# A change to a kernel

A Trainium2 kernel in raw Bass. Each change is traced through the code before it is run; then its result is given, and at the end why.

## The inputs

From the reference program:

~~~python
kernel_name = 'mk_adaln_d1_jaxref_r8_2eb056'
~~~

The reference program's inputs, by name, type and shape:

~~~text
L0_attn_x: float32 [2, 1024, 128]
L0_attn_W_dq: float32 [128, 32]
L0_attn_W_uq: float32 [32, 128]
L0_attn_W_dkv: float32 [128, 32]
L0_attn_W_uk: float32 [32, 128]
L0_attn_W_uv: float32 [32, 128]
L0_attn_W_o: float32 [128, 128]
L0_ffn_Wr1: float32 [128, 32]
L0_ffn_br1: float32 [32]
L0_ffn_Wr2: float32 [32, 8]
L0_ffn_br2: float32 [8]
L0_ffn_Ws1: float32 [128, 512]
L0_ffn_bs1: float32 [512]
L0_ffn_Ws2: float32 [512, 128]
L0_ffn_bs2: float32 [128]
L0_ffn_We1: float32 [8, 128, 512]
L0_ffn_be1: float32 [8, 512]
L0_ffn_We2: float32 [8, 512, 128]
L0_ffn_be2: float32 [8, 128]
L0_c: float32 [2, 128]
L0_wmod: float32 [128, 768]
~~~

## The kernel

This version passes the check below. Parts that the changes do not touch are left out, as marked.

~~~python
from contextlib import ExitStack
import concourse.bass as bass
from concourse import mybir
ALU = mybir.AluOpType
ACT = mybir.ActivationFunctionType
AX_X = mybir.AxisListType.X
F32 = mybir.dt.float32
BF16 = mybir.dt.bfloat16
U32 = mybir.dt.uint32
I32 = mybir.dt.int32
P = 128
LOWEST = -3.0e38
ONES2 = 1.0019378662109375
EPS = 1e-5
# ... lines 15 to 21 stand in the diff
NBUF = 5
def max_units():
    out = []
    for c in range(2):
        for i in range(4 * c, 4 * c + 4):
            w = P * (i - 4 * c + 1)
            n = HALF // w if w < 384 else 1
            if c:
                out += [(c, i, h, 1, 0, HALF, False, 0) for h in range(HQ)]
            out += [(c, i, h, n, HALF * c, w, True, c) for h in range(0, HQ, n)]
    return out
def score_units():
    out = []
    for c in range(2):
        for j in range(4 * c + 4):
            q0 = max(HALF * c, P * j)
            w = HALF * (c + 1) - q0
            n = HALF // w if w < 384 else 1
            out += [(c, j, h, n, q0, w, P * j == q0) for h in range(0, HQ, n)]
    return out
MAXU = max_units()
SCORE = score_units()
NM = len(MAXU)
NU = len(SCORE)
GROUPS = [(c, j) for c in range(2) for j in range(4 * c + 4)]
NG = len(GROUPS)
LAST_MAX = [max(k for k, m in enumerate(MAXU) if m[0] == c) for c in range(2)]
FIRST_SCORE = [min(k for k, u in enumerate(SCORE) if u[0] == c) for c in range(2)]
# ... lines 50 to 57 stand in the diff
def attention_order(tasks):
    order = []
    maxes = [(t, k) for t in range(tasks) for k in range(NM)]
    turns = []
    outs = []
    group = 0
    def turn_due():
        for x in turns:
            x[0] -= 1
        while turns and turns[0][0] <= 0:
            order.append(("turn", *turns.pop(0)[1]))
    def next_max():
        turn_due()
        if maxes:
            t, k = maxes.pop(0)
            order.append(("max", t, k))
            if k in LAST_MAX:
                turns.append([SPLIT, (t, LAST_MAX.index(k))])
    for _ in range(AHEAD):
# ... lines 77 to 83 stand in the diff
            if group % NG in LAST_GROUP:
                outs.append((g + OUT, (group // NG, LAST_GROUP.index(group % NG))))
            group += 1
        while outs and outs[0][0] <= g:
            order.append(("out", *outs.pop(0)[1]))
    while group < tasks * NG:
        order.append(("weigh", group // NG, group % NG))
        if group % NG in LAST_GROUP:
            outs.append((0, (group // NG, LAST_GROUP.index(group % NG))))
        group += 1
    order += [("out", *x) for _, x in outs]
    return order
def adaln_layer(nc, x, cT, wmod, wdqT, wdkvT, wuq, wuk, wuv, wo, wr1, br1, wr2, br2,
                ws1, ws2, bs2, we1, we2, be2, b1T, out):
    B, S, C = x.shape
    assert (B, S, C) == (2, 1024, 128)
    NT = B * S // P
    NE = we1.shape[0]
    FF = ws1.shape[1]
    NF = FF // P
    NQ = 16 // HQ
    T = B * NQ
    ORDER = attention_order(T)
    AUX = [x for x in ORDER if x[0] in ("max", "turn", "out")]
    PLACE = {x: a for a, x in enumerate(AUX)}
    RING = 3
    NLOAD = 21
# ... lines 111 to 117 left out
    with ExitStack() as ctx:
        def sb(name, shape, dt):
            return ctx.enter_context(nc.sbuf_tensor(name, shape, dt))
        def sem(name):
            return ctx.enter_context(nc.semaphore(name))
        sc = ctx.enter_context(nc.psum_tensor("sc", [P, RING, 512], F32))
        mx = ctx.enter_context(nc.psum_tensor("mx", [P, RING, 512], F32))
        oacc = ctx.enter_context(nc.psum_tensor("oacc", [P, 2, 512], F32))
        aux = mx[:, 1:3, :]
        bank = [sc[:, 0, :], sc[:, 1, :], sc[:, 2, :], mx[:, 0, :]]
        x_sb = sb("x_sb", [P, NT, C], F32)
        cT_sb = sb("cT_sb", [P, B], F32)
        cs = sb("cs", [P, B], F32)
        csB = sb("csB", [P, B, P], F32)
        wmod_sb = sb("wmod_sb", [P, 6 * C], F32)
        wd_sb = sb("wd_sb", [32, 2, C], F32)
        wu_sb = sb("wu_sb", [32, 3, C], F32)
        wo_sb = sb("wo_sb", [P, C], F32)
# ... lines 136 to 142 left out
        after = sb("after", [P, HQ, P], BF16)
        later = sb("later", [P, HQ, P], BF16)
        iota8 = sb("iota8", [P, NE], F32)
        wqkv = sb("wqkv", [P, 3, C], F32)
        modT = sb("modT", [P, 6, B], F32)
        scl = sb("scl", [P, 2, B], F32)
        gB = sb("gB", [P, 2, B, C], F32)
        wog = sb("wog", [P, B, C], F32)
# ... lines 151 to 156 left out
        hT = sb("hT", [P, NT * P], F32)
        parts = sb("parts", [P, 2, 3, NT * P], BF16)
        valt = sb("valt", [P, NT, C], F32)
        S3 = sb("S3", [P, 3, 2, HQ * S], BF16)
        vb = sb("vb", [P, 2, 8, HQ, VW], F32)
        pr = sb("pr", [P, NBUF, HQ, HALF], F32)
        mxp = sb("mxp", [P, 2, 2, HQ, 4], F32)
        negm = sb("negm", [P, 2, HQ * 4], F32)
        negr = sb("negr", [P, 2, HQ * 4], F32)
        gsgn, gabs = (pr[:, 0, k, 0:2 * B * C].rearrange("p (k b c) -> p k b c", k=2, b=B) for k in range(2))
        neg3 = sb("neg3", [P, 2, 3, HQ * 4], BF16)
        negT = sb("negT", [3 * HQ * 4, 2, P], BF16)
        osb = sb("osb", [P, 2, 512], F32)
        r1 = osb
# ... lines 171 to 176 stand in the diff
        free = parts[:, :, :, :].rearrange("p a b n -> p (a b n)")
        yk = free[:, 0:4 * NT * C].bitcast(F32).rearrange("p (k n c) -> p k n c", k=2, c=C)
        onehot = free[:, 8192:8192 + 2 * NT * P].rearrange("p (k n b) -> p k n b", k=2, n=NT)
        late = S3[:, 2, :, :].rearrange("p a n -> p (a n)").bitcast(F32)
        acc = late[:, 0:NT * C].rearrange("p (n c) -> p n c", c=C)
        yst = late[:, 2048:2048 + ROWS * C].rearrange("p (n c) -> p n c", c=C)
        xrow = late[:, 3072:3072 + FREE * C].rearrange("p (n c) -> p n c", c=C)
        xTg = late[:, 3584:3584 + 2 * C].rearrange("p (n c) -> p n c", c=C)
        yout = attn
        wT = valt[0:NE + 1, :, :].rearrange("p n c -> p (n c)")
        rows = free[:, 0:2 * NT * C].bitcast(F32).rearrange("p (n c) -> p n c", n=NT)
# ... lines 188 to 190 left out
        wcur = vb[:, :, :, :, :].rearrange("p a j h c -> p a (j h c)")
        hid = pr[:, 4, 0:2, :]
        h2T = hT
        r1T = sb("r1T", [33, NT * P], F32)
# ... lines 195 to 216 left out
        spare = pr[:, 2, :, :]
        isgt = spare[:, 0, 0:NE * NT].rearrange("p (e n) -> p e n", e=NE)
        tiles_e = sb("tiles_e", [P, NE], F32)
        before = spare[:, 0, 128:128 + NE * NE].rearrange("p (a e) -> p a e", e=NE)
# ... lines 221 to 226 left out
        place1 = spare[:, 3, 0:NT * NE].rearrange("p (n e) -> p n e", e=NE)
        posf = sb("posf", [P, 2, NT], F32)
        posi = sb("posi", [P, 2, NT], I32)
        icur = sb("icur", [P, FREE], I32)
# ... lines 231 to 245 stand in the diff
            xn2_ready x2T_ready h2T_ready rt_ready r1T_ready lg_ready ge_ready gx_ready gp_ready wgt_ready wt_ready
            wT_ready up_ready silu_done dn_ready acc_done y_ready wog_ready
            passed_v passed_s passed_p""".split()
        s = {n: sem(n) for n in names}
        x_in = [s["x_in0"], s["x_in1"]]
        parts_out = [s["parts_out0"], s["parts_out1"]]
        s_in = [s[f"s_in{k}"] for k in range(3)]
        rows_in = [s[f"rows_in{k}"] for k in range(FREE)]
# ... lines 254 to 261 stand in the diff
        def _(sp):
# ... lines 263 to 312 stand in the diff
            for f in range(NF):
                sp.dma_start(weights[:, :, FF + C * f:FF + C * f + C],
                             we2.rearrange("e (f p) c -> f p e c", p=P)[f]).then_inc(s["ew_in"], 16)
            sp.wait_ge(s["h2_ready"], 1)
            sp.dma_start(hd.rearrange("(n p) c -> p n c", p=P), rows).then_inc(s["h2_out"], 16)
            G = ROWS // 2
            with sp.Fori(0, ROUTED // ROWS) as u:
                for k in range(2):
                    sp.wait_ge(s["y_done"], G * (2 * u + k) + G + 2)
                    sp.sem_inc(s["passed_s"], 1)
                    sp.dma_start(yd.rearrange("(n p) c -> p n c", p=P)[:, bass.ds(ROWS * u + G * k, G), :],
                                 yst[:, G * k:G * k + G, :]).then_inc(y_stored[k], 16)
            yv = out.rearrange("b (n p) c -> p (b n) c", p=P)
            for g in range(4):
                sp.wait_ge(s["y_ready"], g + 1)
                sp.dma_start(yv[:, 4 * g:4 * g + 4, :], yout[:, 4 * g:4 * g + 4, :]).then_inc(s["y_out"], 16)
            sp.wait_ge(s["y_out"], 64)
        @block.gpsimd
        def _(pool):
            link = [0]
            def chained(ins):
                link[0] += 1
                ins.then_inc(s["chain_p"], 1)
                pool.wait_ge(s["chain_p"], link[0])
# ... lines 337 to 339 left out
            pool.tensor_copy(identb[:, :], ident[:, :]).then_inc(s["const_ready"], 1)
            chained(pool.memset(after[:, :, :], 0.0))
            pool.affine_select(out=after[:, :, :], in_=after[:, :, :], compare_op=ALU.is_ge, fill=LOWEST,
                               base=0, pattern=[[0, HQ], [1, P]], channel_multiplier=-1).then_inc(s["const_ready"], 1)
            chained(pool.memset(later[:, :, :], 0.0))
            pool.affine_select(out=later[:, :, :], in_=later[:, :, :], compare_op=ALU.is_ge, fill=LOWEST,
                               base=0, pattern=[[0, HQ], [-1, P]], channel_multiplier=1).then_inc(s["const_ready"], 1)
# ... lines 347 to 371 stand in the diff
            chained(pool.memset(upper[:, :], 1.0))
            chained(pool.affine_select(out=upper[:, :], in_=upper[:, :], compare_op=ALU.is_ge, fill=0.0,
                                       base=-1, pattern=[[1, P]], channel_multiplier=-1))
            chained(pool.memset(lower[:, :, :], 1.0))
            chained(pool.affine_select(out=lower[:, :, :], in_=lower[:, :, :], compare_op=ALU.is_ge, fill=0.0,
# ... lines 377 to 390 left out
            def values(t):
                _, b, u = place_of(t)
                pool.wait_ge(s["v_done"], 2 * b + 2)
                if t >= 2:
                    pool.wait_ge(s["pv_done"], NG * (t - 1))
                src = valt[:, 8 * b:8 * b + 8, HQ * DK * u:HQ * DK * u + HQ * DK]
                pool.tensor_copy(vb[:, t % 2, :, :, 0:DK],
                                 src.rearrange("p j (h d) -> p j h d", h=HQ)).then_inc(s["vb_ready"], 1)
# ... lines 399 to 403 left out
            pool.tensor_scalar(tiledp, tiled, pnum[:, 0:1], None, ALU.mult).then_inc(s["tiled_ready"], 1)
            pool.wait_ge(s["tiled_ready"], 2)
            pool.tensor_tensor(tiledn, tiled, num[:, 0:NT].unsqueeze(1).unsqueeze(3).broadcast_to([P, 2, NT, ROUTED]),
                               ALU.mult).then_inc(s["tiled_ready"], 1)
            def gather_tile(i, j):
                pool.wait_ge(s["xt_ready"], i + 1)
                pool.sem_inc(s["passed_p"], 1)
                pool.tensor_copy(icur[:, j:j + 1], inv[:, bass.ds(i, 1)]).then_inc(s["idx_ready"], 1)
                pool.wait_ge(s["idx_ready"], i + 1)
                pool.sem_inc(s["passed_p"], 1)
# ... lines 414 to 416 left out
            pool.wait_ge(s["h2_out"], 16)
# ... lines 418 to 423 left out
                for k in range(2):
                    pool.indirect_dma_start(yk[:, k, n, :], None, yd,
                                            bass.IndirectOffsetOnAxis(ap=posi[:, k, n:n + 1], axis=0)
                                            ).then_inc(yk_in[n // 4], 16)
# ... lines 428 to 438 stand in the diff
            def h_out(g):
                act.wait_ge(s["xT_ready"], g + 1)
                if g == 0:
                    act.wait_ge(s["mod_done"], 1)
                act.activation(hT[:, 512 * g:512 * g + 512], bank[g % 2], ACT.Identity,
                               bias=modT[:, 0, g // 2:g // 2 + 1],
                               scale=scl[:, 0, g // 2:g // 2 + 1]).then_inc(s["hT_ready"], 1)
            def hi(n):
                b, kq, half = QK[n]
                act.wait_ge(s["qk_ready"], n + 1)
                act.activation(parts[:, kq, 0, b * S + 512 * half:b * S + 512 * half + 512], qk_bank[n % 3],
                               ACT.Copy).then_inc(s["hi_ready"], 1)
            def mid(n):
                b, kq, half = QK[n]
                act.wait_ge(s["r1_ready"], n + 1)
                act.activation(parts[:, kq, 1, b * S + 512 * half:b * S + 512 * half + 512], r1[:, n % 2, :],
                               ACT.Copy).then_inc(s["mid_ready"], 1)
# ... lines 456 to 474 stand in the diff
                group = NG * t + GROUPS.index((c, j))
                if h == 0 and group >= NBUF:
                    act.wait_ge(s["pv_done"], group - NBUF + 1)
                act.wait_ge(s["score_ready"], g + 1)
                src = sc[:, g % RING, 0:n * w].rearrange("p (h n) -> p h n", h=n)
                at = q0 - HALF * c
                act.activation(pr[:, group % NBUF, h:h + n, at:at + w], src, ACT.Exp,
                               scale=float(DK) ** -0.5).then_inc(s["exp_done"], 1)
            def o_out(t, c):
                act.wait_ge(s["pv_done"], NG * t + LAST_GROUP[c] + 1)
                if t >= 1:
                    act.wait_ge(s["aux_ready"], PLACE["out", t - 1, c] + 1)
                act.activation(osb[:, c, :], oacc[:, c, :], ACT.Copy).then_inc(s["o_done"], 1)
            weighed = []
            for kind, t, k in ORDER:
# ... lines 490 to 498 left out
            for g in range(4):
# ... lines 500 to 502 left out
                act.activation(aT[:, g % 2, :], bank[g], ACT.Copy).then_inc(s["at_done"], 1)
            act.wait_ge(s["var2_ready"], 1)
            act.activation(std[:, :], var[:, :], ACT.Sqrt).then_inc(s["std2_ready"], 1)
            for g in range(4):
                act.wait_ge(s["x2T_ready"], g + 1)
                act.activation(h2T[:, 512 * g:512 * g + 512], bank[g], ACT.Identity,
                               bias=modT[:, 3, g // 2:g // 2 + 1],
                               scale=scl[:, 1, g // 2:g // 2 + 1]).then_inc(s["h2T_ready"], 1)
# ... lines 511 to 524 left out
            act.wait_ge(s["w2_in"], 16 * 9)
# ... lines 526 to 534 left out
            def y_copy(i, j, u):
# ... lines 536 to 538 left out
                act.activation(yst[:, j, :], oacc[:, j % 2, 0:P], ACT.Copy).then_inc(s["y_done"], 1)
# ... lines 540 to 552 left out
        def _(dve):
            link = [0]
            def chained(ins):
                link[0] += 1
                ins.then_inc(s["chain_v"], 1)
                dve.wait_ge(s["chain_v"], link[0])
            def tile_stats(n):
                dve.bn_stats(stats[:, n, :], x_sb[:, n, :])
            def rstd(ns, wait):
                dve.wait_ge(*wait)
                chained(dve.reciprocal(rst[:, ns], std[:, ns]))
                chained(dve.tensor_tensor(nwt[:, ns], rst[:, ns], rst[:, ns], ALU.mult))
                chained(dve.tensor_tensor(nwt[:, ns], nwt[:, ns], var[:, ns], ALU.mult))
                chained(dve.tensor_scalar(nwt[:, ns], nwt[:, ns], -0.5, 1.5, ALU.mult, ALU.add))
                chained(dve.tensor_tensor(rst[:, ns], rst[:, ns], nwt[:, ns], ALU.mult))
            def aggregate(ns, done):
                ins = None
                for n in ns:
                    ins = dve.bn_stats(stats[:, n, :], x_sb[:, n, :])
                chained(ins)
                for n in ns:
                    ins = dve.bn_aggr(mv[:, n, :], stats[:, n, :])
                chained(ins)
                dve.tensor_scalar(var[:, ns[0]:ns[-1] + 1], mv[:, ns[0]:ns[-1] + 1, 1], EPS, None,
                                  ALU.add).then_inc(done, 1)
# ... lines 578 to 608 stand in the diff
                if n >= 2:
                    dve.wait_ge(s["lo_ready"], n - 1)
# ... lines 611 to 625 stand in the diff
                dve.tensor_reduce(mxp[:, c, place, h:h + n, i - 4 * c], mx[:, a % RING, 0:n * w].rearrange(
                    "p (h n) -> p h n", h=n), AX_X, ALU.max).then_inc(s["aux_free"], 1)
            def maxima(t, c, a):
                dve.wait_ge(s["aux_free"], a + 1)
# ... lines 630 to 633 left out
            def neg_out(t, c, a):
                dve.wait_ge(s["aux_ready"], a + 1)
                if t >= 1:
                    dve.wait_ge(s["negrow"], 16 * (2 * t + c - 1))
                dve.tensor_copy(negT[:, c, :], mx[0:3 * HQ * 4, a % RING, 0:64].bitcast(BF16)).then_inc(s["aux_free"], 1)
            def attn_out(t, c, a):
                _, b, u = place_of(t)
# ... lines 641 to 643 left out
                dst = attn[:, 8 * b + 4 * c:8 * b + 4 * c + 4, HQ * DK * u:HQ * DK * u + HQ * DK]
                dve.tensor_tensor(dst.rearrange("p i (h c) -> p i h c", h=HQ), ps[:, :, :, 0:DK],
                                  rden[:, c, :, :].unsqueeze(3).broadcast_to([P, 4, HQ, DK]),
                                  ALU.mult).then_inc(s["aux_free"], 1)
            dve.wait_ge(s["const_ready"], 5)
# ... lines 649 to 700 left out
            dve.tensor_tensor(chosen[:, NE:].rearrange("p (n e) -> p n e", e=NE), lg[:, :, :], gt[:, :, :],
                              ALU.add).then_inc(s["chosen_ready"], 1)
# ... lines 703 to 706 left out
            for k in range(2):
                dst = wsel[:, :, :] if k else wgt[:, :, 0:NE]
                chained(dve.tensor_tensor(dst, sel[k][:, :, :], tw[:, :, k:k + 1].broadcast_to([P, NT, NE]), ALU.mult))
            dve.tensor_tensor(wgt[:, :, 0:NE], wgt[:, :, 0:NE], wsel[:, :, :], ALU.add).then_inc(s["wgt_ready"], 1)
            def wt_out(g):
                dve.wait_ge(s["wt_ready"], g + 1)
                dve.tensor_copy(wT[:, 512 * g:512 * g + 512], aux[0:NE + 1, g % 2, :]).then_inc(s["wT_ready"], 1)
# ... lines 714 to 748 left out
            def shared_out(c, before, done):
# ... lines 750 to 752 left out
                dve.tensor_tensor(acc[:, tiles, :], down_bank(c), gate, ALU.mult).then_inc(s["acc_done"], 1)
                dve.wait_ge(s["acc_done"], done + 1)
# ... lines 755 to 758 left out
            dve.tensor_tensor(inv[:, :], invn[:, :], aux[:, 1, 0:ROUTED], ALU.add).then_inc(s["inv_ready"], 1)
# ... lines 760 to 763 left out
            def x_copy(i, j):
                dve.wait_ge(s["xt_ready"], FREE + i + 1)
                dve.tensor_copy(xTg[:, j % 2, :], aux[:, j % 2, 0:P]).then_inc(s["xt_done"], 1)
# ... lines 767 to 781 left out
            dve.wait_ge(s["ew_in"], 16 * (NF + 1))
            dve.wait_ge(s["w2_in"], 16 * 9)
# ... lines 784 to 806 left out
            for g in range(4):
                tiles = slice(4 * g, 4 * g + 4)
                dve.wait_ge(yk_in[g], 16 * 8)
                gate = gB[:, 1, g // 2:g // 2 + 1, :].broadcast_to([P, 4, C])
                for n in range(4 * g, 4 * g + 4):
                    ins = dve.tensor_scalar(yk[:, 0, n, :], yk[:, 0, n, :], tw[:, n, 0:1], None, ALU.mult)
                chained(ins)
                for n in range(4 * g, 4 * g + 4):
                    ins = dve.scalar_tensor_tensor(out=yk[:, 0, n, :], in0=yk[:, 1, n, :], scalar=tw[:, n, 1:2],
                                                   in1=yk[:, 0, n, :], op0=ALU.mult, op1=ALU.add)
                chained(ins)
                chained(dve.tensor_tensor(yk[:, 0, tiles, :], yk[:, 0, tiles, :], gate, ALU.mult))
                dve.tensor_tensor(yout[:, tiles, :], yk[:, 0, tiles, :], acc[:, tiles, :], ALU.add).then_inc(s["y_ready"], 1)
# ... lines 820 to 840 stand in the diff
                for i in range(4):
                    n = 4 * g + i
                    pe.wait_ge(s["xn_ready"], n + 1)
                    ins = pe.transpose(bank[g % 2][:, P * i:P * i + P], xn[:, n, :], ident[:, :])
                ins.then_inc(s["xT_ready"], 1)
            def project(n):
                b, kq, half = QK[n]
                pe.wait_ge(s["hT_ready"], 2 * b + half + 1)
                if n >= 3:
                    pe.wait_ge(s["r1_ready"], n - 2)
                pe.matmul(qk_bank[n % 3], wqkv[:, 1 - kq, :], hT[:, b * S + 512 * half:b * S + 512 * half + 512],
# ... lines 852 to 863 stand in the diff
            x_turn(1)
# ... lines 865 to 876 stand in the diff
                c, i, h0, n, k0, w, diagonal, _ = MAXU[k]
                r3, _, _ = place_of(t)
# ... lines 879 to 885 stand in the diff
                    kk = S * (h0 + m) + k0
                    ins = pe.matmul(dst[:, w * m:w * m + w], S3[0:CROSS, r3, 1, q:q + P],
                                    S3[0:CROSS, r3, 0, kk:kk + w], start=(m == 0), stop=True,
                                    skip_group_check=(m > 0))
                if diagonal:
                    ins = pe.matmul(dst[:, 0:n * w].rearrange("p (h n) -> p h n", h=n)[:, :, w - P:w], identb[:, :],
                                    later[:, 0:n, :], start=False, stop=True, skip_group_check=True)
                ins.then_inc(s["aux_ready"], 1)
            def turn_max(t, c, a):
                pe.wait_ge(s["neg3_ready"], 2 * t + c + 1)
                pe.wait_ge(s["aux_free"], a - RING + 1)
                pe.transpose(mx[0:3 * HQ * 4, a % RING, 0:64].bitcast(BF16),
                             neg3[:, c, :, :].rearrange("p a c -> p (a c)"), identb[:, :]).then_inc(s["aux_ready"], 1)
            def score_unit(t, k):
                c, j, h0, n, q0, w, diagonal = SCORE[k]
                r3, _, _ = place_of(t)
# ... lines 902 to 915 stand in the diff
                                    after[:, 0:n, :], start=False, stop=True, skip_group_check=True)
                ins.then_inc(s["score_ready"], 1)
            def weigh(t, k):
                c, j = GROUPS[k]
                at = max(HALF * c, P * j) - HALF * c
                group = NG * t + k
                pe.wait_ge(s["exp_done"], NU * t + LAST_SCORE[k] + 1)
# ... lines 923 to 926 left out
                for h in range(HQ):
                    ins = pe.matmul(oacc[VW * h:VW * h + VW, c, at:HALF], vb[:, t % 2, j, h, :],
                                    pr[:, group % NBUF, h, at:HALF], start=(j == 0), stop=(j == 4 * c + 3))
                ins.then_inc(s["pv_done"], 1)
            def turn_out(t, c, a):
                pe.wait_ge(s["o_done"], 2 * t + c + 1)
                pe.wait_ge(s["aux_free"], a - RING + 1)
# ... lines 934 to 941 stand in the diff
                elif kind == "turn":
                    turn_max(t, k, PLACE[kind, t, k])
                elif kind == "score":
                    score_unit(t, k)
                elif kind == "weigh":
                    weigh(t, k)
                else:
                    turn_out(t, k, PLACE[kind, t, k])
            pe.wait_ge(s["exp_done"], NU * T)
            pe.wait_ge(s["aux_free"], len(AUX))
            pe.wait_ge(s["wog_ready"], 1)
            for k in range(2):
                for b in range(B):
                    ins = pe.matmul(aux[:, 0, P * (2 * k + b):P * (2 * k + b) + P], csB[:, b, :],
                                    wmod_sb[:, C * (3 + k):C * (4 + k)], start=True, stop=True)
            ins.then_inc(s["rowmod_ready"], 1)
            for g in range(5):
# ... lines 959 to 963 left out
                if g:
# ... lines 965 to 968 left out
                    else:
                        pe.wait_ge(s["o_done"], 2 * T)
# ... lines 971 to 974 left out
            pe.wait_ge(s["w2_in"], 16 * 9)
# ... lines 976 to 1002 left out
            def down(k, c, w, silus=None):
                pe.wait_ge(s["silu_done"], (NF * k if silus is None else silus) + NF)
                if silus is not None:
                    pe.wait_ge(s["y_done"], ROUTED + 2)
                elif k >= 2:
                    pe.wait_ge(s["acc_done"], k - 1)
                for i in range(4):
                    n = 4 * c + i
                    dst = oacc[:, c % 2, P * i:P * i + P]
# ... lines 1012 to 1051 left out
            def turn_rows(i, j, u):
# ... lines 1053 to 1055 left out
                pe.transpose(aux[:, j % 2, 0:P], xrow[:, j % FREE, :], ident[:, :]).then_inc(s["xt_ready"], 1)
# ... lines 1057 to 1064 left out
            def down_tile(i, j):
# ... lines 1066 to 1069 left out
                pe.wait_ge(s["y_done"], i + 1)
# ... lines 1071 to 1094 left out
def kernel(**inputs):
# ... lines 1096 to 1101 left out
    NE, F = a["ffn_be1"].shape
    biases = _np.concatenate([a["ffn_be1"], row(a["ffn_bs1"])], 0).reshape(NE + 1, F // 128, 128)
    data = {
        "x": a["attn_x"], "cT": a["c"].T, "wmod": a["wmod"], "wdqT": a["attn_W_dq"].T, "wdkvT": a["attn_W_dkv"].T,
        "wuq": a["attn_W_uq"], "wuk": a["attn_W_uk"], "wuv": a["attn_W_uv"], "wo": a["attn_W_o"],
        "wr1": a["ffn_Wr1"], "br1": a["ffn_br1"].reshape(-1, 1), "wr2": a["ffn_Wr2"], "br2": row(a["ffn_br2"]),
        "ws1": a["ffn_Ws1"], "ws2": a["ffn_Ws2"], "bs2": row(a["ffn_bs2"]), "we1": a["ffn_We1"], "we2": a["ffn_We2"],
        "be2": a["ffn_be2"], "b1T": biases.transpose(2, 0, 1).reshape(128, -1),
# ... lines 1110 to 1120 left out
~~~

## The check

Each version is built for the chip and then run in the instruction-level simulator with its race detector on. The run must end, and the outputs must be finite and agree with the reference within bounds. A version can fail by a data race, a semaphore race, a deadlock, NaN or inf, wrong values, a read of memory that it has not written, or a refusal by the build. The simulator fills memory that was never written with NaN and refuses most reads of bytes that still belong to an earlier tile.

## Change 1, to the kernel above

~~~diff
--- before.py
+++ after.py
@@ -15,7 +15,6 @@
 HQ = 4
 DK = 8
 VW = 32
-NEG_ROW = 96
 CROSS = 72
 HALF = 512
 QW = HQ * HALF
@@ -50,8 +49,8 @@
 LAST_SCORE = [max(k for k, u in enumerate(SCORE) if u[0:2] == g) for g in GROUPS]
 FIRST_OF = [min(k for k, u in enumerate(SCORE) if u[0:2] == g) for g in GROUPS]
 LAST_GROUP = [max(k for k, g in enumerate(GROUPS) if g[0] == c) for c in range(2)]
-AHEAD = 26
-CATCH_UP = 14
+AHEAD = 18
+CATCH_UP = 11
 SPLIT = 5
 LAG = 3
 OUT = 3
@@ -77,7 +76,7 @@
         next_max()
     for g in range(tasks * NU):
         order.append(("score", g // NU, g % NU))
-        for _ in range(2 if g < CATCH_UP else 1):
+        for _ in range(3 if g < CATCH_UP else 1):
             next_max()
         while group < tasks * NG and NU * (group // NG) + LAST_SCORE[group % NG] <= g - LAG:
             order.append(("weigh", group // NG, group % NG))
@@ -171,6 +170,7 @@
         rden = sb("rden", [P, 2, 4, HQ], F32)
         attn = sb("attn", [P, NT, C], F32)
         xn = attn
+        ones3 = pr[0:3, NBUF - 1, :, :].rearrange("p h n -> p (h n)").bitcast(BF16)
         aT = hT[:, 0:1024].rearrange("p (a n) -> p a n", a=2)
         sT = pr[:, 0:2, :, :]
         weights = S3[:, 0:2, :, :].rearrange("p s a n -> p (s a n)").bitcast(F32).rearrange("p (e n) -> p e n", e=NE)
@@ -231,15 +231,15 @@
         bcur = sb("bcur", [P, FREE, NF], F32)
         sh_up = sb("sh_up", [P, FF], F32)
         sh_dn = sb("sh_dn", [P, NF, C], F32)
-        kd = nc.dram_tensor("k_parts", [T, HQ, 3, DK, S], BF16, kind="Internal").ap()
-        qd = nc.dram_tensor("q_parts", [T, HQ, 3, DK, S], BF16, kind="Internal").ap()
+        kd = nc.dram_tensor("k_parts", [T, HQ, DK, 3, S], BF16, kind="Internal").ap()
+        qd = nc.dram_tensor("q_parts", [T, HQ, DK, 3, S], BF16, kind="Internal").ap()
         hd = nc.dram_tensor("hidden_rows", [TOK, C], F32, kind="Internal").ap()
         yd = nc.dram_tensor("sorted_results", [ROUTED * P, C], F32, kind="Internal").ap()
-        names = """x_in0 x_in1 w_in w2_in parts_out0 parts_out1 s_in0 s_in1 s_in2 negrow y_out y_done ew_in h2_out
+        names = """x_in0 x_in1 c_in wm_in wq_in w2_in k_out q_out parts_out0 parts_out1 ones_out first_in0 first_in1 s_in0 s_in1 s_in2 negrow y_out y_done ew_in h2_out
             rows_in0 rows_in1 rows_in2 rows_in3 y_stored0 y_stored1 yk_in0 yk_in1 yk_in2 yk_in3
             chosen_ready prefix_ready rowmod_ready h2_ready onehot_ready tiled_ready numbered inv_sum
             inv_ready idx_ready te_ready xt_ready xt_done up_w down_w
-            const_ready pad_ready chain_v chain_p chain_a cs_ready csb_ready comp_ready wqkv_ready mod_ready mod_done
+            const_ready pad_ready chain_v chain_p chain_a cs_ready csb_ready comp_ready wqkv_ready mod_ready mod_done gates_ready gates_read
             var_ready std_ready xn_ready xT_ready hT_ready qk_ready hi_ready r1_ready mid_ready lo_ready
             v_ready v_done aux_ready aux_free negm_ready neg3_ready score_ready exp_done
             vb_ready pv_done o_done at_ready at_done pj_ready x2_done var2_ready std2_ready
@@ -254,8 +254,10 @@
         y_stored = [s[f"y_stored{k}"] for k in range(2)]
         yk_in = [s[f"yk_in{k}"] for k in range(4)]
         block = ctx.enter_context(nc.Block())
-        QK = [(b, kq, half) for b in range(B) for kq in range(2) for half in range(2)]
-        qk_bank = [bank[2], bank[3], oacc[:, 1, :]]
+        QK = [(b, kq, half) for b in range(B) for half in range(2) for kq in range(2)]
+        done = lambda b, kq, half: QK.index((b, kq, half)) + 1
+        qk_bank = [bank[2], oacc[:, 0, :], oacc[:, 1, :]]
+        v_bank = [aux[:, 0, :], aux[:, 1, :], bank[0], bank[1]]
         def place_of(t):
             return (t + 1) % 3, t // NQ, t % NQ
         @block.sync
@@ -263,50 +265,68 @@
             xv = x.rearrange("b (n p) c -> b p n c", p=P)
             sp.dma_start(x_sb[:, 0:8, :], xv[0]).then_inc(x_in[0], 16)
             sp.dma_start(x_sb[:, 8:16, :], xv[1]).then_inc(x_in[1], 16)
+            def store_first(half):
+                cols = slice(HALF * half, HALF * half + HALF)
+                for kq, dst in ((0, kd), (1, qd)):
+                    for part in range(3):
+                        sp.wait_ge((s["hi_ready"], s["mid_ready"], s["lo_ready"])[part], done(0, kq, half))
+                        sp.dma_start(dst[0, :, :, part, cols].rearrange("h d n -> (h d) n"),
+                                     parts[0:HQ * DK, kq, part, cols]).then_inc(s[("k_out", "q_out")[kq]], 16)
+            def store_parts(b):
+                own = 0 if b else HQ * DK
+                for kq, dst in ((0, kd), (1, qd)):
+                    for part in range(3):
+                        sp.wait_ge((s["hi_ready"], s["mid_ready"], s["lo_ready"])[part], done(b, kq, 1))
+                        sp.dma_start(dst.rearrange("t h d a n -> (t h d) a n")[P * b + own:P * b + P, part, :],
+                                     parts[own:P, kq, part, b * S:(b + 1) * S]).then_inc(parts_out[b], 16)
+            def load_k(t, cols, sem):
+                r3, _, _ = place_of(t)
+                src = kd[t].rearrange("h d a n -> (d a) h n")
+                for a in range(3):
+                    sp.dma_start(S3[24 * a:24 * a + 24, r3, 0, :].rearrange("r (h n) -> r h n", h=HQ)[:, :, cols],
+                                 src[:, :, cols]).then_inc(sem, 16)
+            def load_q(t, c, sem):
+                r3, _, _ = place_of(t)
+                src = qd[t].rearrange("h d a n -> d a h n")
+                for a in range(3):
+                    for b3 in range(3):
+                        sp.dma_start(S3[24 * a + b3:24 * a + 24:3, r3, 1, QW * c:QW * c + QW].rearrange(
+                            "r (h n) -> r h n", h=HQ), src[:, a, :, HALF * c:HALF * c + HALF]).then_inc(sem, 16)
+            def load(t):
+                r3, b, _ = place_of(t)
+                sp.wait_ge(parts_out[b], 96)
+                if t >= 3:
+                    sp.wait_ge(s["score_ready"], NU * (t - 2))
+                load_k(t, slice(0, S), s_in[r3])
+                for c in range(2):
+                    load_q(t, c, s_in[r3])
+            def neg_rows(t, c):
+                r3, _, _ = place_of(t)
+                sp.wait_ge(s["aux_free"], PLACE["turn", t, c] + 1)
+                sp.dma_start(S3[CROSS:CROSS + 3, r3, 1, QW * c:QW * c + QW].rearrange("r (s q) -> r s q", q=P),
+                             negT[:, c, :]).then_inc(s["negrow"], 16)
+            sp.wait_ge(x_in[1], 16)
             for dst, src in ((wr1_sb[:, :], wr1), (br1_sb[:, :], br1), (wr2_sb[0:32, :], wr2),
                              (wr2_sb[32:33, :], br2), (be2_sb[0:NE, :], be2), (be2_sb[NE:NE + 1, :], bs2),
                              (b1_sb[:, :], b1T), (sh_up[:, :], ws1),
                              (sh_dn[:, :, :], ws2.rearrange("(f p) c -> p f c", p=P))):
                 sp.dma_start(dst, src).then_inc(s["w2_in"], 16)
-            def store_parts(b):
-                for kq, dst in ((0, kd), (1, qd)):
-                    for part in range(3):
-                        done = 4 * b + 2 * kq + 2
-                        sp.wait_ge((s["hi_ready"], s["mid_ready"], s["lo_ready"])[part], done)
-                        sp.dma_start(
-                            dst[NQ * b:NQ * b + NQ, :, part, :, :].rearrange("t h d n -> (t h) d n"),
-                            parts[:, kq, part, b * S:(b + 1) * S]).then_inc(parts_out[b], 16)
-            def load(t):
-                r3, b, u = place_of(t)
-                sp.wait_ge(parts_out[b], 96)
-                if t >= 3:
-                    sp.wait_ge(s["score_ready"], NU * (t - 2))
-                kt = kd[NQ * b + u:NQ * b + u + 1].rearrange("t h a d n -> (t h) a d n")
-                qt = qd[NQ * b + u:NQ * b + u + 1].rearrange("t h a d n -> (t h) a d n")
-                for a in range(3):
-                    sp.dma_start(S3[24 * a:24 * a + 24, r3, 0, :].rearrange("r (h n) -> r h n", h=HQ),
-                                 kt.rearrange("h b d n -> (b d) h n")).then_inc(s_in[r3], 16)
-                    for b3 in range(3):
-                        r = 24 * a + 8 * b3
-                        for c in range(2):
-                            sp.dma_start(S3[r:r + 8, r3, 1, QW * c:QW * c + QW].rearrange("r (h n) -> r h n", h=HQ),
-                                         qt[:, a, :, HALF * c:HALF * c + HALF].rearrange("h d n -> d h n")
-                                         ).then_inc(s_in[r3], 16)
-            def neg_rows(t, c):
-                r3, _, _ = place_of(t)
-                sp.wait_ge(s["aux_free"], PLACE["turn", t, c] + 1)
-                sp.dma_start(S3[NEG_ROW:NEG_ROW + 3, r3, 1, QW * c:QW * c + QW].rearrange("r (s q) -> r s q", q=P),
-                             negT[:, c, :]).then_inc(s["negrow"], 16)
+            for c in range(2):
+                store_first(c)
+                sp.wait_ge(s["k_out"], 48 * c + 48)
+                load_k(0, slice(HALF * c, HALF * c + HALF), s[f"first_in{c}"])
+                sp.wait_ge(s["q_out"], 48 * c + 48)
+                load_q(0, c, s[f"first_in{c}"])
             store_parts(0)
-            sp.wait_ge(s["pad_ready"], 1)
-            load(0)
             load(1)
+            neg_rows(0, 0)
             store_parts(1)
+            neg_rows(0, 1)
             load(2)
-            for t in range(T):
+            for t in range(1, T):
                 for c in range(2):
                     neg_rows(t, c)
-                if t >= 1 and t + 2 < T:
+                if t + 2 < T:
                     load(t + 2)
             sp.wait_ge(s["score_ready"], NU * (T - 1))
             sp.dma_start(weights[:, :, 0:FF], we1.rearrange("e c f -> c e f")).then_inc(s["ew_in"], 16)
@@ -347,25 +367,20 @@
             pool.memset(mxp[:, :, :, :, :], LOWEST).then_inc(s["const_ready"], 1)
             pool.iota(iota8[:, :], pattern=[[1, NE]], base=0, channel_multiplier=0,
                       allow_small_or_imprecise_dtypes=True).then_inc(s["const_ready"], 1)
+            chained(pool.memset(ones3[:, :].bitcast(F32), ONES2))
+            pool.sem_inc(s["pad_ready"], 1)
+            chained(pool.memset(vb[:, :, :, :, :], 0.0))
+            chained(pool.memset(vb[:, :, :, :, DK:DK + 1], 1.0))
             for k in range(2):
                 pool.sem_inc(y_stored[k], 1)
             pool.wait_ge(s["const_ready"], 5)
-            for r3 in (1, 2, 0):
-                chained(pool.memset(S3[64:128, r3, :, :].bitcast(F32), 0.0))
-                ins = pool.memset(S3[NEG_ROW:NEG_ROW + 3, r3, 0, :].bitcast(F32), ONES2)
-                if r3:
-                    chained(ins)
-            ins.then_inc(s["pad_ready"], 1)
-            pool.memset(r1T[32:33, :], 1.0).then_inc(s["pad_ready"], 1)
-            pool.wait_ge(s["pad_ready"], 2)
             for n, (b, kq, half) in enumerate(QK):
                 cols = slice(b * S + 512 * half, b * S + 512 * half + 512)
                 pool.wait_ge(s["mid_ready"], n + 1)
                 pool.tensor_tensor(parts[:, kq, 2, cols], r1[:, n % 2, :], parts[:, kq, 1, cols],
                                    ALU.subtract).then_inc(s["lo_ready"], 1)
-                if n == 3:
-                    chained(pool.memset(vb[:, :, :, :, :], 0.0))
-                    chained(pool.memset(vb[:, :, :, :, DK:DK + 1], 1.0))
+            pool.memset(r1T[32:33, :], 1.0).then_inc(s["pad_ready"], 1)
+            pool.wait_ge(s["pad_ready"], 2)
             chained(pool.memset(wgt[:, :, NE:NE + 1], 1.0))
             chained(pool.memset(ones[:, :], 1.0))
             chained(pool.memset(chosen[:, 0:NE], 0.0))
@@ -428,11 +443,16 @@
         @block.scalar
         def _(act):
             act.sem_inc(s["y_done"], 2)
-            for dst, src in ((cT_sb[:, :], cT), (wmod_sb[:, :], wmod), (wd_sb[:, 0, :], wdqT), (wd_sb[:, 1, :], wdkvT),
-                             (wu_sb[:, 0, :], wuq), (wu_sb[:, 1, :], wuk), (wu_sb[:, 2, :], wuv), (wo_sb[:, :], wo)):
-                act.dma_start(dst, src).then_inc(s["w_in"], 16)
-            act.wait_ge(s["w_in"], 128)
+            act.dma_start(cT_sb[:, :], cT).then_inc(s["c_in"], 16)
+            act.dma_start(wmod_sb[:, :], wmod).then_inc(s["wm_in"], 16)
+            for dst, src in ((wd_sb[:, 0, :], wdqT), (wd_sb[:, 1, :], wdkvT), (wu_sb[:, 0, :], wuq),
+                             (wu_sb[:, 1, :], wuk), (wu_sb[:, 2, :], wuv), (wo_sb[:, :], wo)):
+                act.dma_start(dst, src).then_inc(s["wq_in"], 16)
+            act.wait_ge(s["c_in"], 16)
             act.activation(cs[:, :], cT_sb[:, :], ACT.Silu).then_inc(s["cs_ready"], 1)
+            act.wait_ge(s["pad_ready"], 1)
+            for r3 in range(3):
+                act.dma_start(S3[CROSS:CROSS + 3, r3, 0, :], ones3[:, :]).then_inc(s["ones_out"], 16)
             def root(b):
                 act.wait_ge(s["var_ready"], b + 1)
                 act.activation(std[:, 8 * b:8 * b + 8], var[:, 8 * b:8 * b + 8], ACT.Sqrt).then_inc(s["std_ready"], 1)
@@ -456,19 +476,28 @@
             def v_out(g):
                 act.wait_ge(s["v_ready"], g + 1)
                 act.activation(
-                    valt[:, 4 * g:4 * g + 4, :], aux[:, g % 2, :].rearrange("p (n c) -> p n c", n=4),
+                    valt[:, 4 * g:4 * g + 4, :], v_bank[g].rearrange("p (n c) -> p n c", n=4),
                     ACT.Copy).then_inc(s["v_done"], 1)
-            for b in range(B):
-                root(b)
-                h_out(2 * b)
-                h_out(2 * b + 1)
-                for k in range(4):
-                    hi(4 * b + k)
-                    if k:
-                        mid(4 * b + k - 1)
-                mid(4 * b + 3)
-                v_out(2 * b)
-                v_out(2 * b + 1)
+            root(0)
+            h_out(0)
+            h_out(1)
+            for n in (0, 2):
+                hi(n)
+                hi(n + 1)
+                mid(n)
+                mid(n + 1)
+            root(1)
+            h_out(2)
+            h_out(3)
+            v_out(0)
+            v_out(1)
+            for n in (4, 6):
+                hi(n)
+                hi(n + 1)
+                mid(n)
+                mid(n + 1)
+            v_out(2)
+            v_out(3)
             def exps(t, k):
                 c, j, h, n, q0, w, _ = SCORE[k]
                 g = NU * t + k
@@ -578,31 +607,6 @@
             def normalise(n, done):
                 dve.tensor_scalar(xn[:, n, :], x_sb[:, n, :], mv[:, n, 0:1], rst[:, n:n + 1], ALU.subtract,
                                   ALU.mult).then_inc(done, 1)
-            dve.wait_ge(x_in[0], 16)
-            aggregate(list(range(8)), s["var_ready"])
-            dve.wait_ge(s["cs_ready"], 1)
-            for b in range(B):
-                ins = dve.tensor_copy(csB[:, b, :], cs[:, b:b + 1].broadcast_to([P, P]))
-            ins.then_inc(s["csb_ready"], 1)
-            dve.wait_ge(s["comp_ready"], 1)
-            dve.tensor_copy(wqkv[:, :, :], aux[:, 0, 0:384].rearrange("p (a c) -> p a c", a=3)).then_inc(s["wqkv_ready"], 1)
-            rstd(slice(0, 8), (s["std_ready"], 1))
-            for n in range(8):
-                normalise(n, s["xn_ready"])
-            dve.wait_ge(s["mod_ready"], 1)
-            chained(dve.tensor_copy(modT[:, :, :], aux[:, 1, 0:12].rearrange("p (j b) -> p j b", b=B)))
-            for k in range(2):
-                ins = dve.tensor_scalar(scl[:, k, :], modT[:, 3 * k + 1, :], 1.0, None, ALU.add)
-            ins.then_inc(s["mod_done"], 1)
-            gps = oacc[:, 0, :].rearrange("p (k b c) -> p k b c", k=2, b=B)
-            chained(dve.tensor_scalar(gsgn[:, :, :, :], gps, 0.0, 2.0, ALU.is_ge, ALU.mult))
-            chained(dve.tensor_scalar(gsgn[:, :, :, :], gsgn[:, :, :, :], -1.0, None, ALU.add))
-            chained(dve.tensor_tensor(gabs[:, :, :, :], gps, gsgn[:, :, :, :], ALU.mult))
-            chained(dve.scalar_tensor_tensor(out=gB[:, :, :, :], in0=gabs[:, :, :, :], scalar=0.25,
-                                             in1=gsgn[:, :, :, :], op0=ALU.max, op1=ALU.mult))
-            for b in range(B):
-                ins = dve.tensor_tensor(wog[:, b, :], wo_sb[:, :], gB[:, 0, b, :], ALU.mult)
-            ins.then_inc(s["wog_ready"], 1)
             def residue(n):
                 b, kq, half = QK[n]
                 dve.wait_ge(s["hi_ready"], n + 1)
@@ -611,15 +615,49 @@
                 dve.tensor_tensor(r1[:, n % 2, :], qk_bank[n % 3],
                                   parts[:, kq, 0, b * S + 512 * half:b * S + 512 * half + 512],
                                   ALU.subtract).then_inc(s["r1_ready"], 1)
+            dve.wait_ge(x_in[0], 16)
+            aggregate(list(range(8)), s["var_ready"])
+            rstd(slice(0, 8), (s["std_ready"], 1))
             for n in range(4):
-                residue(n)
+                normalise(n, s["xn_ready"])
+            dve.wait_ge(s["mod_ready"], 1)
+            chained(dve.tensor_copy(modT[:, :, :], aux[:, 1, 0:12].rearrange("p (j b) -> p j b", b=B)))
+            for k in range(2):
+                ins = dve.tensor_scalar(scl[:, k, :], modT[:, 3 * k + 1, :], 1.0, None, ALU.add)
+            ins.then_inc(s["mod_done"], 1)
+            dve.wait_ge(s["comp_ready"], 1)
+            dve.tensor_copy(wqkv[:, :, :], aux[:, 0, 0:384].rearrange("p (a c) -> p a c", a=3)).then_inc(s["wqkv_ready"], 1)
+            for n in range(4, 8):
+                normalise(n, s["xn_ready"])
             dve.wait_ge(x_in[1], 16)
             aggregate(list(range(8, 16)), s["var_ready"])
+            residue(0)
+            residue(1)
+            dve.wait_ge(s["cs_ready"], 1)
+            for b in range(B):
+                ins = dve.tensor_copy(csB[:, b, :], cs[:, b:b + 1].broadcast_to([P, P]))
+            ins.then_inc(s["csb_ready"], 1)
+            residue(2)
+            residue(3)
             rstd(slice(8, 16), (s["std_ready"], 2))
             for n in range(8, 16):
                 normalise(n, s["xn_ready"])
-            for n in range(4, 8):
-                residue(n)
+            residue(4)
+            residue(5)
+            dve.wait_ge(s["gates_ready"], 1)
+            gps = bank[3].rearrange("p (k b c) -> p k b c", k=2, b=B)
+            chained(dve.tensor_scalar(gsgn[:, :, :, :], gps, 0.0, 2.0, ALU.is_ge, ALU.mult))
+            chained(dve.tensor_scalar(gsgn[:, :, :, :], gsgn[:, :, :, :], -1.0, None, ALU.add))
+            chained(dve.tensor_tensor(gabs[:, :, :, :], gps, gsgn[:, :, :, :], ALU.mult))
+            dve.sem_inc(s["gates_read"], 1)
+            chained(dve.scalar_tensor_tensor(out=gB[:, :, :, :], in0=gabs[:, :, :, :], scalar=0.25,
+                                             in1=gsgn[:, :, :, :], op0=ALU.max, op1=ALU.mult))
+            residue(6)
+            residue(7)
+            dve.wait_ge(s["wq_in"], 96)
+            for b in range(B):
+                ins = dve.tensor_tensor(wog[:, b, :], wo_sb[:, :], gB[:, 0, b, :], ALU.mult)
+            ins.then_inc(s["wog_ready"], 1)
             def max_unit(t, k, a):
                 c, i, h, n, _, w, _, place = MAXU[k]
                 dve.wait_ge(s["aux_ready"], a + 1)
@@ -820,21 +858,24 @@
         @block.tensor
         def _(pe):
             pe.sem_inc(s["xt_ready"], FREE)
-            pe.wait_ge(s["w_in"], 128)
+            pe.wait_ge(s["cs_ready"], 1)
+            pe.wait_ge(s["wm_in"], 16)
+            for j in range(6):
+                ins = pe.matmul(aux[:, 1, 2 * j:2 * j + 2], wmod_sb[:, C * j:C * j + C], cs[:, :], start=True, stop=True)
+            ins.then_inc(s["mod_ready"], 1)
+            pe.wait_ge(s["wq_in"], 96)
             for k in range(3):
                 ins = pe.matmul(aux[:, 0, P * k:P * k + P], wd_sb[:, min(k, 1), :], wu_sb[:, k, :],
                                 start=True, stop=True)
             ins.then_inc(s["comp_ready"], 1)
-            pe.wait_ge(s["cs_ready"], 1)
-            for j in range(6):
-                pe.matmul(aux[:, 1, 2 * j:2 * j + 2], wmod_sb[:, C * j:C * j + C], cs[:, :], start=True, stop=True)
-            pe.wait_ge(s["csb_ready"], 1)
-            for k in range(2):
-                for b in range(B):
-                    ins = pe.matmul(oacc[:, 0, P * (2 * k + b):P * (2 * k + b) + P], csB[:, b, :],
-                                    wmod_sb[:, C * (3 * k + 2):C * (3 * k + 3)], start=True, stop=True)
-            ins.then_inc(s["mod_ready"], 1)
             pe.wait_ge(s["const_ready"], 2)
+            def gates():
+                pe.wait_ge(s["csb_ready"], 1)
+                for k in range(2):
+                    for b in range(B):
+                        ins = pe.matmul(bank[3][:, P * (2 * k + b):P * (2 * k + b) + P], csB[:, b, :],
+                                        wmod_sb[:, C * (3 * k + 2):C * (3 * k + 3)], start=True, stop=True)
+                ins.then_inc(s["gates_ready"], 1)
             def x_turn(g):
                 if g >= 2:
                     pe.wait_ge(s["hT_ready"], g - 1)
@@ -852,12 +893,12 @@
                           start=True, stop=True).then_inc(s["qk_ready"], 1)
             def project_v(g):
                 if g >= 2:
-                    pe.wait_ge(s["v_done"], g - 1)
+                    pe.wait_ge(s["hT_ready"], g + 1)
                 elif g == 1:
                     pe.wait_ge(s["mod_done"], 1)
                 for i in range(4):
                     n = 4 * g + i
-                    ins = pe.matmul(aux[:, g % 2, P * i:P * i + P], hT[:, P * n:P * n + P], wqkv[:, 2, :],
+                    ins = pe.matmul(v_bank[g][:, P * i:P * i + P], hT[:, P * n:P * n + P], wqkv[:, 2, :],
                                     start=True, stop=True)
                 ins.then_inc(s["v_ready"], 1)
             x_turn(0)
@@ -865,12 +906,15 @@
             pe.wait_ge(s["wqkv_ready"], 1)
             for n in range(4):
                 project(n)
+            x_turn(2)
+            x_turn(3)
             project_v(0)
             project_v(1)
-            x_turn(2)
-            x_turn(3)
-            for n in range(4, 8):
-                project(n)
+            project(4)
+            project(5)
+            gates()
+            project(6)
+            project(7)
             project_v(2)
             project_v(3)
             def max_scores(t, k, a):
@@ -879,7 +923,10 @@
                 if a >= RING:
                     pe.wait_ge(s["aux_free"], a - RING + 1)
                 if k == 0:
-                    pe.wait_ge(s_in[r3], 16 * NLOAD * (t // 3 + 1))
+                    if t:
+                        pe.wait_ge(s_in[r3], 16 * NLOAD * (t // 3 + (t % 3 > 0)))
+                if t == 0 and k in (0, LAST_MAX[0] + 1):
+                    pe.wait_ge(s[f"first_in{c}"], 16 * 12)
                 dst = mx[:, a % RING, :]
                 for m in range(n):
                     q = QW * (i // 4) + HALF * (h0 + m) + P * (i % 4)
@@ -902,14 +949,18 @@
                 g = NU * t + k
                 if g >= RING:
                     pe.wait_ge(s["exp_done"], g - RING + 1)
+                if g == 0:
+                    pe.wait_ge(s["ones_out"], 48)
+                    pe.wait_ge(s["v_done"], 4)
+                    pe.wait_ge(s["r1_ready"], 8)
                 if k == FIRST_SCORE[c]:
                     pe.wait_ge(s["negrow"], 16 * (2 * t + c + 1))
                 dst = sc[:, g % RING, :]
                 for m in range(n):
                     kk = S * (h0 + m) + P * j
                     q = QW * c + HALF * (h0 + m) + q0 - HALF * c
-                    ins = pe.matmul(dst[:, w * m:w * m + w], S3[0:NEG_ROW + 3, r3, 0, kk:kk + P],
-                                    S3[0:NEG_ROW + 3, r3, 1, q:q + w], start=(m == 0), stop=True,
+                    ins = pe.matmul(dst[:, w * m:w * m + w], S3[0:CROSS + 3, r3, 0, kk:kk + P],
+                                    S3[0:CROSS + 3, r3, 1, q:q + w], start=(m == 0), stop=True,
                                     skip_group_check=(m > 0))
                 if diagonal:
                     ins = pe.matmul(dst[:, 0:n * w].rearrange("p (h n) -> p h n", h=n)[:, :, 0:P], identb[:, :],
@@ -934,8 +985,8 @@
                 for i in range(4):
                     ins = pe.transpose(mx[:, a % RING, P * i:P * i + P], osb[:, c, P * i:P * i + P], ident[:, :])
                 ins.then_inc(s["aux_ready"], 1)
-            pe.wait_ge(s["v_done"], 4)
-            pe.wait_ge(s["r1_ready"], 8)
+            pe.wait_ge(s["v_done"], 2)
+            pe.wait_ge(s["gates_read"], 1)
             for kind, t, k in ORDER:
                 if kind == "max":
                     max_scores(t, k, PLACE[kind, t, k])
~~~

### Trace

1. Hunks in order.
- `NEG_ROW` removed; `AHEAD` 18, `CATCH_UP` 11, three `next_max()` per early score.
- New alias `ones3` on `pr[0:3, 4]`.
- `kd`/`qd` become `[T, HQ, DK, 3, S]`; new semaphores.
- `QK` order becomes (b, half, kq); `qk_bank` = sc2, oacc0, oacc1; `v_bank` = mx1, mx2, sc0, sc1.
- SP: `store_first`, `load_k`, `load_q`, half loads on `first_in`; `neg_rows` writes rows 72:75; `pad_ready` wait removed.
- Pool: S3 memsets removed; `ones3` and `vb` memsets early; `r1T` memset later.
- ACT: `w_in` split in three; three DMAs `ones3` to S3; prologue reordered.
- DVE: prologue reordered; gates read from `bank[3]` = mx0.
- PE: `gates()`, `project_v` waits, `s_in` counts, score contraction 0:75, waits moved to `g == 0`.

2. Shapes. `ones3` is 4*512 fp32 = 4096 bf16 = `HQ * S` per row, matching `S3[72:75, r3, 0, :]`. Row order: K row = 24a' + 3d + b from `(d a)`; Q row = 24a + b3 + 3d holds part a. Row 24a+3d+b pairs q part a with k part b, giving all nine pairs. Merges `(h d)`, `(t h d)`, `(d a)` have uniform strides. `S3[24*a+b3:24*a+24:3]` is a partition step of 3 in dim 0 of a DMA destination; the Trainium skill does not say whether that is refused. Rows 72:75 of side 1 are written by `neg_rows` before `negrow`; rows 75 and above are no longer read.

3. Staged stores. Does `sp.wait_ge(s["k_out"], 48)` have an ambiguous meaning? Only three stores on `k_out` are outstanding at c=0; the c=1 stores issue after both waits. Same for `q_out` 48, then 96. `done(0,kq,half)` = 1,2,3,4 matches `hi(n)` incrementing to n+1. `store_parts(0)` covers rows 32:128 (tasks 1 to 3), still six DMAs = 96. `first_in{c}`: 3 + 9 = 12 DMAs, wait 16*12. `load`: 3 + 18 = 21 = `NLOAD`.

4. `s_in` counts, r3 = (t+1)%3. t=1: slot 2, first load, 0+1 = 1. t=2: slot 0, 1. t=3: slot 1, first on `s_in` because task 0 used `first_in`, 1+0 = 1. t=4: 2. t=6: 2. t=7: slot 2, third, 3. All agree. Task 0, c=0 max units have i<4, keys 0:512 and q half 0, covered by `first_in0`; c=1 starts at k = `LAST_MAX[0]+1` under `first_in1`.

5. Order. c=0 max units: 1+2+4+4 = 11, `LAST_MAX[0]` = 10; c=1 adds 16+11, NM = 38. Score units: c=0: 4+4+2+1 = 11; c=1: 16+11 = 27; NU = 38. The turn (0,0) falls due five calls after max 10, call index 15, inside `AHEAD` 18, so before score 0. After score 10, calls total 18+33 = 51; max 37 is call 37, turn (0,1) at call 42, before score 11 needs `negrow` 32. Steady lead: after score g, calls = 51+(g−10) = g+41. Old: 26+28+(g−13) = g+41. Same lead. Max (1,0) is call 38, issued after score 6 or 7.

6. Deadlock on SP? `load(1)` needs only the projection stores. `neg_rows(0,0)` needs turn (0,0), which needs max 11 to 14 of task 0 ahead on PE, on `first_in1`, already issued. `store_parts(1)` needs `lo_ready` 8, independent of attention. `neg_rows(0,1)` needs turn (0,1) at call 42, behind max (1,0..3) on `s_in[2]` from `load(1)`, issued, and scores 0 to 7 on `negrow` 16, issued. `load(2)` follows; max (2,0) is call 76, after score 35, which needs only `negrow` 32. No cycle.

7. Prologue cycle check. PE: mod, comp, `x_turn(0)`, `x_turn(1)` (xn 8), project 0 to 3 (3 waits `r1_ready` 1), `x_turn(2)` (xn 9 to 12). DVE: residues 0 to 3, then `rstd` on `std_ready` 2; ACT `root(1)` follows mid(3), needing residue(3). residue(2) needs `lo_ready` 1 from mid(0): ACT runs hi0, hi1, mid0, mid1, hi2. project(4) waits `r1_ready` 2, `hT_ready` 3. residue(4) needs hi(4), after `v_out(1)`, after `project_v(1)`, all earlier on PE. DVE waits `gates_ready` after residue(5); `gates()` precedes project(6), which waits `r1_ready` 4; project(7) waits 5. `pad_ready` 1 comes early from Pool. All resolvable.

8. PSUM banks. `project_v(0)` overwrites mx1, read by the `wqkv` copy: PE waited `wqkv_ready`. `project_v(1)` overwrites mx2 after `mod_done`, which follows the chained `modT` copy. DVE reads mx2 while PE writes mx1: different banks. `project_v(2)` writes sc0 after `hT_ready` 3, `project_v(3)` sc1 after 4; those are the `h_out` reads. `gates()` writes mx0, no earlier user now. Max units start after `v_done` 2 and `gates_read` 1, freeing mx1, mx2, mx0; `gates_read` follows a `chained` wait, so the read is complete. Score 0 waits `v_done` 4 and `r1_ready` 8 for sc0 to sc2; residue follows hi, so ACT's reads are done too. `weigh` writes oacc0 after score 0. `h_out(0)` waits `mod_done`, raised before normalise 4 to 7.

9. `ones3` against `exps` on `pr` slot 4. The exps for group 4 follow `score_ready`, after PE's `ones_out` 48 wait at g == 0. Closed. The DMAs read it after `pad_ready` 1, a `sem_inc` after the chained memset. The S3 ones rows persist across reloads, since `load_k` writes rows 0:72.

10. `pad_ready` 1 and 2: ACT waits 1; the second increment comes from Pool later, after the first, from the `r1T` memset. Could ACT's wait be met by either? The value passes 1 only through the first increment, which is complete before the memset issues.

11. `gsgn`/`gabs` on `pr` slot 0 against exps of group 0. The last read is the chained `gB` op, before residue(6); score 0 waits `r1_ready` 8. Closed. `wog` reads neither.

12. `r1 = osb`: `o_out` follows `pv_done`; Pool's lo(7) reads `r1[:, 1]`. `o_out(0,0)` writes `osb[:, 0]`, read by lo(6). Is `o_out(0,0)` ordered after lo(6)? residue(7) waits `lo_ready` 6, covering only lo(5). The chain: `o_out` after weigh, after `vb_ready` presumably (lines 923 to 926 left out), and Pool's `values(0)` follows the lo loop with `chained` waits after it. `values` is issued after those chained memsets, so that path orders it if weigh waits `vb_ready`; those lines are unchanged. `o_out(0,1)` is also covered by `negrow` 32 through `store_parts(1)`.

13. `xn = attn`: `attn_out` for task 0 follows all `x_turn` on PE. `csB`, `cs`, `wmod_sb` reads are behind `csb_ready`, `cs_ready`, `wm_in`. Max units of task 0 now run while `neg_rows` and ones DMAs write rows 72:75; they read 0:72 only. `neg_rows(t,c)` for t≥3 reuse is unchanged.

14. Weighing. No printed line yields a certain fault. The riskiest new accesses are the step-3 partition DMA in `load_q`, whose legality is unstated, and the `pr` slot 4 alias, closed by `pe.wait_ge(s["ones_out"], 48)`. The forecast is a pass.

Verdict before the run: it passes the check (chance of passing: 66 in 100).

### Result

The version failed with a data race.

~~~text
RaceCondition: Serialization hazard (Pool instruction with Q7 core 2 writing SBUF partitions 32-47 then Pool instruction with Q7 core 0 writing SBUF partitions 32-47): the earlier instruction is Pool instruction #25 and engine Pool is only synchronized with Pool instructions through #23 when the current instruction issues; two Q7 cores both reading, or both writing, the same 16 SBUF partitions at the same time can corrupt data and hang the Pool engine (seen on trn2 hardware). Make the Pool engine wait for the earlier instruction's completion before it issues the current one.
Earlier instruction:
I-431 :  PL TensorTensor wait:S[mid_ready]>=8 out=[dt.bfloat16@parts_set+11776:[[12288, 128], [1, 512]]] in=[dt.float32@osb_set+512:[[1024, 128], [1, 512]], dt.bfloat16@parts_set+9728:[[12288, 128], [1, 512]]] op=AluOpType.subtract  update:S[lo_ready]++1
Current instruction:
I-432 :  PL Memset out=[dt.float32@r1T_set+65536:[[2048, 1], [1, 2048]]] mode=Const constant=1065353216  update:S[pad_ready]++1
~~~

## Trying a fix

The earlier instruction, Pool #25, is the last `lo_ready` subtraction (`n == 7`). Its operands start at partition 0, so Q7 core 2 writes partitions 32-47. The current `r1T[32:33, :]` memset starts at partition 32, so core 0 writes there. Program order does not hold the cores together. `mid_ready` 8 follows `residue(7)`, whose `lo_ready` 6 wait covers six subtractions, through #23; #24 and #25 stay uncovered. The change moved this memset from before the loop to directly behind it, and dropped the chained `vb` memsets from the loop. With the memset where it now stands, a repair has to make Pool wait for all eight subtractions before it; a wait after it is too late. The early `ones3` memset starts at partition 0, and `wgt` follows `pad_ready` 2, so neither repeats the slip.

~~~diff
--- before.py
+++ after.py
@@ -380,4 +380,5 @@
                 pool.tensor_tensor(parts[:, kq, 2, cols], r1[:, n % 2, :], parts[:, kq, 1, cols],
                                    ALU.subtract).then_inc(s["lo_ready"], 1)
+            pool.wait_ge(s["lo_ready"], len(QK))
             pool.memset(r1T[32:33, :], 1.0).then_inc(s["pad_ready"], 1)
             pool.wait_ge(s["pad_ready"], 2)
~~~

`len(QK)` is 8, and only the eight loop subtractions raise `lo_ready`, so the wait covers #24 and #25 and can always be met. It adds no increment and no memory, and it also puts `values(0)` behind the last reads of `r1`. What remains is a second fault that the early stop may have hidden, in the step-3 partition DMAs or the rearranged attention; the counts traced there agree, so a pass is likely. Chance of passing: 83 in 100.

The patched version passed the check.

The pass confirms that the wait ahead of the memset cures the reported hazard, and that the check finds no second fault behind it; a chip run is not part of it. The patch waits no further than needed: a count of 7 would leave the last subtraction open. With the memset where it now stands, a wait or an explicit drain before it is needed; that wait is not the only repair. By the printed lines, issuing the memset and its `pad_ready` 2 wait before the loop, as the old code did, would also keep the two cores apart; that was not run. That only the eight subtractions raise `lo_ready` is read from the printed lines, and some lines are left out. The other hunks passed together, none alone.

## Why change 1 failed

The deciding rule is about partitions, not bytes: `parts` and `r1T` share none. The Trainium skill, GPSIMD Engine Reference, says that consecutive Pool instructions are no barrier between the cores. Before the change, the memset's only unfinished predecessor on Pool wrote `S3[NEG_ROW:NEG_ROW + 3]`, partitions 96 to 98, and `pool.wait_ge(s["pad_ready"], 2)` then held the loop back.

The trace in hindsight. Step 1 noted "`r1T` memset later", and step 10 looked at it only as a semaphore source: "the second increment comes from Pool later, after the first, from the `r1T` memset". No step examined its new predecessor on Pool. Step 12 even held the number, "covering only lo(5)", but applied it to `osb` alone. Step 14's "No printed line yields a certain fault" is therefore false: the diff prints the memset at partition 32 directly behind the loop, with no wait of Pool on the last two subtractions.

Counts to correct: in step 6, call 42 follows score 8, so scores 0 to 8 come before it, not 0 to 7, and call 76 follows score 36, not 35; no conclusion changes. The step-3 partition DMA that step 14 ranked among the riskiest is also in the patched version, so the check accepts it; on a chip it is not run.

To carry over. When a Pool instruction is moved next to others whose operands start at a different partition, check whether two different Q7 cores may both write, or both read, the same 16-partition group at the same time, in any tensor. Check this against the Pool instructions before its new place and against those after it. Look for a wait on Pool, between the two, that covers the earlier one's completion, either directly or through another engine's semaphore.
